# A change to a kernel

A Trainium2 kernel in Tile. Each change is traced through the code before it is run; then its result is given, and at the end why.

## The reference

~~~python
import numpy as np
import jax
import jax.numpy as jnp
def _softmax(x, axis=-1):
    return jax.nn.softmax(x, axis=axis)
def _gelu(x):
    return jax.nn.gelu(x, approximate=True)
def _silu(x):
    return jax.nn.silu(x)
def _sigmoid(x):
    return jax.nn.sigmoid(x)
def _layernorm(x, axis=-1, eps=1e-05):
    m = jnp.mean(x, axis=axis, keepdims=True)
    v = jnp.var(x, axis=axis, keepdims=True)
    return (x - m) / jnp.sqrt(v + eps)
def _scatter_add(tgt, idx, src, axis=0):
    return tgt.at[idx].add(src)
def _segment_sum(src, seg, n):
    return jax.ops.segment_sum(src, seg, n)
kernel_name = 'mk_pixart_seq_d1_seqx_r2_67aa4b'
def setup_inputs(seed: int=0):
    np.random.seed(seed)
    _w = jnp.asarray
    def _rec_inputs():
        import jax
        import jax.numpy as jnp
        _rk = jax.random.key(seed)
        x = -0.0003929 + 0.9999 * jax.random.normal(jax.random.fold_in(_rk, 1), (16, 1024, 512), jnp.float32)
        _lenS = 1024 - jax.random.randint(jax.random.fold_in(_rk, 7), (16,), 0, max(1, 1024 // 4) + 1, jnp.int32)
        _lenS2 = 64 - jax.random.randint(jax.random.fold_in(_rk, 8), (16,), 0, max(1, 64 // 4) + 1, jnp.int32)
        _ctx_1024P = jax.random.normal(jax.random.fold_in(_rk, 11), (16, 16, 512), jnp.float32)
        _ctx_1024c = jax.random.dirichlet(jax.random.fold_in(_rk, 511), 0.3 * jnp.ones((16,), jnp.float32), (16, 64))
        _ctx_1024t = jnp.einsum('bsk,bkd->bsd', _ctx_1024c, _ctx_1024P)
        _ctx_1024t = _ctx_1024t * jax.lax.rsqrt(jnp.mean(jnp.square(_ctx_1024t)) + 1e-12) * 0.953939
        ctx_1024 = -1.39393e-06 + 0.999914 * (_ctx_1024t + 0.3 * jax.random.normal(jax.random.fold_in(_rk, 611), (16, 64, 512), jnp.float32))
        cond_1024 = -0.00920427 + 1.00102 * jax.random.normal(jax.random.fold_in(_rk, 12), (16, 512), jnp.float32)
        return (x, ctx_1024, cond_1024)
    x, ctx_1024, cond_1024 = _rec_inputs()
    def _L0_xcond_setup():
        import jax, jax.numpy as jnp
        import numpy as np
        EPS = 1e-05
        def _ada_ln(x, c, W_ss, b_ss):
            mu = jnp.mean(x, axis=-1, keepdims=True)
            var = jnp.mean((x - mu) ** 2, axis=-1, keepdims=True)
            h = (x - mu) / jnp.sqrt(var + EPS)
            ss = jax.nn.silu(c) @ W_ss + b_ss
            scale, bias = jnp.split(ss, 2, axis=-1)
            return (1.0 + scale)[:, None, :] * h + bias[:, None, :]
        key = jax.random.key(seed)
        ks = jax.random.split(key, 12)
        B, Lq, Lkv, H = (8, 1024, 256, 512)
        s = 0.02
        return {'x_q': jax.random.normal(ks[0], (B, Lq, H), jnp.float32), 'x_kv': jax.random.normal(ks[1], (B, Lkv, H), jnp.float32), 't_vec': jax.random.normal(ks[2], (B, H), jnp.float32), 'Wq': jax.random.normal(ks[3], (H, H), jnp.float32) * s, 'bq': jnp.zeros((H,), jnp.float32), 'Wkv': jax.random.normal(ks[4], (H, 2 * H), jnp.float32) * s, 'bkv': jnp.zeros((2 * H,), jnp.float32), 'Wp': jax.random.normal(ks[5], (H, H), jnp.float32) * s, 'bp': jnp.zeros((H,), jnp.float32), 'Wss_q': jax.random.normal(ks[6], (H, 2 * H), jnp.float32) * s, 'bss_q': jnp.zeros((2 * H,), jnp.float32), 'Wss_kv': jax.random.normal(ks[7], (H, 2 * H), jnp.float32) * s, 'bss_kv': jnp.zeros((2 * H,), jnp.float32)}
    _L0_xcond_all = _L0_xcond_setup()
    _L0_xcond_in = {k: v for k, v in _L0_xcond_all.items() if k in ('Wq', 'bq', 'Wkv', 'bkv', 'Wp', 'bp', 'Wss_q', 'bss_q', 'Wss_kv', 'bss_kv')}
    del _L0_xcond_all
    return {'x': x, 'ctx_1024': ctx_1024, 'cond_1024': cond_1024, 'L0_xcond_Wq': _L0_xcond_in['Wq'], 'L0_xcond_bq': _L0_xcond_in['bq'], 'L0_xcond_Wkv': _L0_xcond_in['Wkv'], 'L0_xcond_bkv': _L0_xcond_in['bkv'], 'L0_xcond_Wp': _L0_xcond_in['Wp'], 'L0_xcond_bp': _L0_xcond_in['bp'], 'L0_xcond_Wss_q': _L0_xcond_in['Wss_q'], 'L0_xcond_bss_q': _L0_xcond_in['bss_q'], 'L0_xcond_Wss_kv': _L0_xcond_in['Wss_kv'], 'L0_xcond_bss_kv': _L0_xcond_in['bss_kv']}
def reference(x, ctx_1024, cond_1024, L0_xcond_Wq, L0_xcond_bq, L0_xcond_Wkv, L0_xcond_bkv, L0_xcond_Wp, L0_xcond_bp, L0_xcond_Wss_q, L0_xcond_bss_q, L0_xcond_Wss_kv, L0_xcond_bss_kv):
    import jax
    import jax.numpy as jnp
    def _L0_xcond_ref(x_q, x_kv, t_vec, Wq, bq, Wkv, bkv, Wp, bp, Wss_q, bss_q, Wss_kv, bss_kv):
        import jax, jax.numpy as jnp
        import numpy as np
        EPS = 1e-05
        def _ada_ln(x, c, W_ss, b_ss):
            mu = jnp.mean(x, axis=-1, keepdims=True)
            var = jnp.mean((x - mu) ** 2, axis=-1, keepdims=True)
            h = (x - mu) / jnp.sqrt(var + EPS)
            ss = jax.nn.silu(c) @ W_ss + b_ss
            scale, bias = jnp.split(ss, 2, axis=-1)
            return (1.0 + scale)[:, None, :] * h + bias[:, None, :]
        B, Lq, H = x_q.shape
        Lkv = x_kv.shape[1]
        nh = 16
        dh = H // nh
        xq = _ada_ln(x_q, t_vec, Wss_q, bss_q)
        xkv = _ada_ln(x_kv, t_vec, Wss_kv, bss_kv)
        q = (xq @ Wq + bq).reshape(B, Lq, nh, dh)
        kv = (xkv @ Wkv + bkv).reshape(B, Lkv, 2, nh, dh)
        k = kv[:, :, 0]
        v = kv[:, :, 1]
        scores = jnp.einsum('bqhd,bkhd->bhqk', q, k) / jnp.sqrt(jnp.float32(dh))
        attn = jax.nn.softmax(scores, axis=-1)
        out = jnp.einsum('bhqk,bkhd->bqhd', attn, v).reshape(B, Lq, H)
        return x_q + (out @ Wp + bp)
    x = _L0_xcond_ref(x, ctx_1024, cond_1024, L0_xcond_Wq, L0_xcond_bq, L0_xcond_Wkv, L0_xcond_bkv, L0_xcond_Wp, L0_xcond_bp, L0_xcond_Wss_q, L0_xcond_bss_q, L0_xcond_Wss_kv, L0_xcond_bss_kv)
    return x
_drawn_inputs = setup_inputs
def setup_inputs(seed=0):
    import zlib
    import numpy as np
    out = dict(_drawn_inputs(seed))
    spreads = {'L0_xcond_bq': (0.0, 2.0),
     'L0_xcond_bkv': (0.0, 0.1),
     'L0_xcond_bp': (0.0, 0.1),
     'L0_xcond_bss_q': (0.0, 0.8),
     'L0_xcond_bss_kv': (0.0, 0.341)}
    factors = {'L0_xcond_Wq': 6.191, 'L0_xcond_Wss_q': 8.0}
    for name, (base, spread) in spreads.items():
        noise = np.random.default_rng([zlib.crc32(name.encode()), seed]).standard_normal(out[name].shape)
        drawn = base * np.exp(spread * noise) if base else spread * noise
        out[name] = jnp.asarray(drawn.astype(out[name].dtype))
    for name, factor in factors.items():
        out[name] = (out[name] * factor).astype(out[name].dtype)
    return out
~~~

## The kernel

This version passes the check below. Parts that the changes do not touch are left out, as marked.

~~~python
import math
from contextlib import ExitStack
import concourse.bass as bass
import concourse.tile as tile
from concourse import mybir
from concourse._compat import with_exitstack
from concourse.masks import make_identity
F32 = mybir.dt.float32
AF = mybir.ActivationFunctionType
ALU = mybir.AluOpType
AX = mybir.AxisListType
PSUM = bass.MemoryType.PSUM
P = 128
EPS = 1e-5
@with_exitstack
def cross_attention_block(
    ctx: ExitStack,
    tc: tile.TileContext,
    x: bass.AP,
    context: bass.AP,
    cond: bass.AP,
    w_q: bass.AP,
# ... lines 23 to 32 left out
):
    nc = tc.nc
    B, LQ, H = x.shape
    LKV = context.shape[1]
    NH = 16
    DH = H // NH
    NC = H // P
    HPC = P // DH
    TB = 512
    NT = TB // P
    BPB = LQ // TB
    NB = B * BPB
    NJ = TB // 32
    HK = LKV // 2
    SCALE = 1.0 / math.sqrt(DH)
    assert H == 512 and 2 * LKV == P and BPB == 2 and NC == 4 and HPC == 4 and B == 16
    const = ctx.enter_context(tc.tile_pool(name="const", bufs=1))
    xpool = ctx.enter_context(tc.tile_pool(name="xpool", bufs=2))
    hpool = ctx.enter_context(tc.tile_pool(name="hpool", bufs=1))
    qpool = ctx.enter_context(tc.tile_pool(name="qpool", bufs=2))
    big = ctx.enter_context(tc.tile_pool(name="big", bufs=1))
    rpool = ctx.enter_context(tc.tile_pool(name="rpool", bufs=1))
    opool = ctx.enter_context(tc.tile_pool(name="opool", bufs=1))
    kvpool = ctx.enter_context(tc.tile_pool(name="kvpool", bufs=1))
    wpool = ctx.enter_context(tc.tile_pool(name="wpool", bufs=1))
    dram = ctx.enter_context(tc.tile_pool(name="dram", bufs=2, space=bass.MemoryType.DRAM))
    small = ctx.enter_context(tc.tile_pool(name="small", bufs=3))
    ps_s = ctx.enter_context(tc.tile_pool(name="ps_s", bufs=2, space=PSUM))
    ps_m = ctx.enter_context(tc.tile_pool(name="ps_m", bufs=1, space=PSUM))
    ctx.enter_context(tc.manual_schedule())
    nc.scalar.preload_act_table_set("natural_log_exp_and_others")
    ring = [0, 1, 2, 3]
    def bank(name, k=None):
        if k is None:
            k = ring.pop(0)
            ring.append(k)
        return ps_m.tile([P, TB], F32, tag=f"mm{k}", name=name)
    early = opool.tile([P, NC, TB], F32, tag="ot", name="early").rearrange("p c n -> p (c n)")
    room = [0]
    def early_tile(p, n):
        room[0] += n
        return early[:p, room[0] - n : room[0]]
    c_sb = early_tile(B, H)
    nc.sync.dma_start(c_sb, cond)
    x_tiles, r_tiles = {}, {}
    def rows_of(a, i):
        b, s = divmod(i, BPB)
        return a[b, s * TB : (s + 1) * TB, :].rearrange("(t p) h -> p t h", p=P)
    GROUPS = {"A": 0, "B": 1}
    PER = B // len(GROUPS)
    def load_x(i):
        t = xpool.tile([P, NT, H], F32, tag="x", name=f"x_{i}")
        nc.sync.dma_start(t, context_rows(i) if i in GROUPS else rows_of(x, i))
        x_tiles[i] = t
    def context_rows(i):
        b = GROUPS[i] * PER
        rows = context[b : b + PER].rearrange("b k h -> (b k) h")
        return rows.rearrange("(t p) h -> p t h", p=P)
    def load_first(k):
        if k == 0:
            x_tiles["A"] = xpool.tile([P, NT, H], F32, tag="x", name="x_A")
        nc.sync.dma_start(x_tiles["A"][:, k, :], context_rows("A")[:, k, :])
    def load_residual(i):
        tag = "r" if i < NB - 1 else "x"
        r = xpool.tile([P, NT, H], F32, tag=tag, name=f"r_{i}")
        nc.sync.dma_start(r, rows_of(x, i))
        r_tiles[i] = r
    w_ss = {}
    SS_HOMES = {
# ... lines 102 to 106 left out
    def load_scale_shift(name, w, j):
        pool, tag = SS_HOMES[name, j]
        t = pool.tile([P, NC, H], F32, tag=tag, name=f"wss_{name}_{j}")
# ... lines 110 to 124 left out
    NBR = 6 * NC
    brow = [early_tile(2 * NC, P), early_tile(NBR - 2 * NC, P)]
    BIASES = (((b_ss_kv, 2 * NC),), ((b_ss_q, 2 * NC), (b_q, NC), (b_kv[0:H], NC)))
    def load_biases(k):
        at = 0
        for src, n in BIASES[k]:
            nc.sync.dma_start(brow[k][at : at + n, :], src.rearrange("(r f) -> r f", f=P))
            at += n
    w_k_sb = big.tile([P, NC, H], F32, tag="big3", name="w_k_sb")
    wv_sums = xpool.tile([P, 4, NC // 2, H // 2], F32, tag="r", name="wv_sums")
    w_v_sb = xpool.tile([P, NC, H], F32, tag="r", name="w_v_sb")
    def load_context_weights(j, m):
        t = (w_k_sb, w_v_sb)[j]
        half = H // 2
        at = j * H + m * half
        nc.sync.dma_start(
            t[:, :, m * half : (m + 1) * half],
            w_kv[:, at : at + half].rearrange("(c p) o -> p c o", p=P),
        )
    w_q_sb = const.tile([P, NC, H], F32, name="w_q_sb")
    def load_query_weights():
        nc.sync.dma_start(w_q_sb, w_q.rearrange("(c p) o -> p c o", p=P))
    b_v_sb = opool.tile([P, H], F32, tag="s1", name="b_v_sb")
    def load_value_bias():
        b = b_kv[H : 2 * H].rearrange("(o h) -> o h", o=1)
        nc.sync.dma_start(b_v_sb, b.to_broadcast([P, H]))
    b_p_sb = const.tile([P, H], F32, name="b_p_sb")
    w_p_sb = const.tile([P, NC, H], F32, name="w_p_sb")
    def load_projection_bias():
        nc.sync.dma_start(b_p_sb, b_p.rearrange("(o h) -> o h", o=1).to_broadcast([P, H]))
    def load_projection():
        nc.sync.dma_start(w_p_sb, w_p.rearrange("(c p) o -> p c o", p=P))
# ... lines 157 to 159 left out
    ident = const.tile([P, P], F32, name="ident")
    make_identity(nc, ident)
    eps_sb = const.tile([P, 1], F32, name="eps_sb")
    nc.vector.memset(eps_sb, EPS)
    ln_half = const.tile([P, 1], F32, name="ln_half")
    nc.vector.memset(ln_half, -math.log(2.0))
    BW = 32
    WARM = 34
# ... lines 168 to 180 left out
    bias_t = const.tile([P, NBR], F32, name="bias_t")
    bq_t = bias_t[:, 4 * NC : 5 * NC]
    bk_t = bias_t[:, 5 * NC : 6 * NC]
    def biases(k):
        n = (2 * NC, 4 * NC)[k]
        pb = bank("pb", 1)
        nc.tensor.transpose(pb[:, :n], brow[k], ident[:n, :n])
        if k == 0:
            nc.vector.tensor_copy(bias_t[:, 2 * NC : 4 * NC], pb[:, :n])
        else:
            nc.vector.tensor_copy(bias_t[:, : 2 * NC], pb[:, : 2 * NC])
            nc.vector.tensor_copy(bias_t[:, 4 * NC :], pb[:, 2 * NC : n])
        at = 2 * NC if k == 0 else 0
        nc.vector.tensor_scalar_add(bias_t[:, at : at + NC], bias_t[:, at : at + NC], 1.0)
    ss, pss_tiles = {}, {}
    spares = {}
    def spare(name, half):
        if half == 0:
            spares[name] = ps_s.tile([P, 2, TB], F32, tag="s", name=name)
        return spares[name][:, half, :]
# ... lines 201 to 215 left out
    def scale_shift_taken(name, h, n=1):
        ssr[name, h] = early_tile(P, n * P)
        nc.vector.tensor_copy(ssr[name, h], pss_tiles[name][0][:, h * P : (h + n) * P])
    def scale_shift(name, off, h, n=1):
        rows = ssr.pop((name, h))
        pst = pss_tiles[name][1]
        if h == 0:
            ss[name] = const.tile([P, 2 * NC, BW], F32, name=f"ss_{name}")
# ... lines 224 to 237 left out
    def row_stats(mv, r):
        bs = small.tile([P, 6], F32, tag="bs", name="bs")
        nc.vector.bn_stats(bs, r)
        nc.vector.bn_aggr(mv, bs)
    def rstd_of(mv, n, apart):
        rstd = small.tile([P, 2, NT], F32, tag="rstdq", name="rstdq")[:, :, :n]
        work = small.tile([P, 4, NT], F32, tag="workq", name="workq")[:, :, :n]
# ... lines 245 to 264 left out
    def q_stats(i, ts=range(NT)):
        if ts[0] == 0:
            q_mv[i] = small.tile([P, NT, 2], F32, tag="mvq", name=f"mvq_{i}")
        for t in ts:
            row_stats(q_mv[i][:, t, :], x_tiles[i][:, t, :])
    def q_scale(i):
        q_rstd[i] = rstd_of(q_mv.pop(i), NT, True)
    def first_scale(h):
        q_rstd["A", h] = rstd_of(q_mv["A"][:, 2 * h : 2 * h + 2, :], 2, False)
    def normalise(dst, src, rstd, j):
        nc.scalar.activation(
            dst, src, AF.Identity, bias=rstd[:, 1, j : j + 1], scale=rstd[:, 0, j : j + 1]
        )
    def hidden(i, ts):
        for t in ts:
            row = x_tiles[i][:, t, :]
            rstd, k = (q_rstd["A", t // 2], t % 2) if i == "A" else (q_rstd[i], t)
            if i == "A" and t % 2 == 0:
                nc.vector.tensor_scalar(
                    row, row, rstd[:, 0, k : k + 1], rstd[:, 1, k : k + 1], ALU.mult, ALU.add
                )
            else:
                normalise(row, row, rstd, k)
    def residual(i, ts=range(NT)):
        for t in ts:
            nc.gpsimd.tensor_add(r_tiles[i][:, t, :], r_tiles[i][:, t, :], b_p_sb)
    k_tiles, v_tiles = {}, {}
    xt_tiles, qt_tiles, ht_tiles = {}, {}, {}
    def turn(i, ts):
        if ts[0] == 0:
            ht_tiles[i] = hpool.tile([P, 4, NC, NT, 32], F32, tag="ht", name=f"ht_{i}")
        for t in ts:
            nc.vector.transpose(
                ht_tiles[i][:, :, :, t, :].rearrange("p k c b -> p c k b"),
                x_tiles[i][:, t, :].rearrange("p (c k b) -> p c k b", c=NC, k=4),
            )
        if ts[-1] == NT - 1:
            x_tiles.pop(i)
    def features_tile(i):
        if i in GROUPS:
            pool, tag = (big, "big0") if i == "A" else (qpool, "vb")
            t = pool.tile([P, NC, TB], F32, tag=tag, name=f"xk_{i}", bufs=1)
        else:
            t = qpool.tile([P, 4, NC, NT * 32], F32, tag="xt", name=f"xt_{i}")
        xt_tiles[i] = t
        return t
    def move(i, two=False):
        ht = ht_tiles.pop(i)
        xt = features_tile(i)
        for k in range(4):
            for g in range(4):
                (nc.gpsimd if two and g % 2 else nc.sync).dma_start(
                    xt[32 * k : 32 * k + 32, g],
                    ht[32 * g : 32 * g + 32, k].rearrange("p c t b -> p c (t b)"),
                )
    def turned_features(i, t):
        if t == 0:
            features_tile(i)
        if t < 2:
            spares[i, t] = ps_s.tile([P, 2, TB], F32, tag="s", name=f"pxk_{i}_{t}")
        turned[i, t] = spares[i, t % 2][:, t // 2, :]
        for c in range(NC):
            nc.tensor.transpose(
                turned[i, t][:, c * P : (c + 1) * P], x_tiles[i][:, t, c * P : (c + 1) * P], ident
            )
# ... lines 330 to 345 left out
    def turned_products():
        features_tile(0)
        pxt.extend(spare(f"pxt_{c // 2}", c % 2) for c in range(NC))
        for t in range(NT):
            for c in range(NC):
                nc.tensor.transpose(
                    pxt[c][:, t * P : (t + 1) * P], x_tiles[0][:, t, c * P : (c + 1) * P], ident
                )
        x_tiles.pop(0)
    def turned_scaled(c):
        nc.scalar.activation(
            xt_tiles[0][:, :, c].rearrange("p g (t b) -> p t g b", t=NT),
            pxt[c].rearrange("p (t g b) -> p t g b", t=NT, g=4),
            AF.Identity,
            scale=ss["q"][:, c, 0:1],
            bias=ss["q"][:, NC + c, 0:1],
        )
    def scale_features(i, cs=range(NC)):
        xt, b = xt_tiles[i], i // BPB
        for c in cs:
            nc.scalar.activation(
                xt[:, :, c, :],
                xt[:, :, c, :],
                AF.Identity,
                scale=ss["q"][:, c, b : b + 1],
                bias=ss["q"][:, NC + c, b : b + 1],
            )
    HO, HT, HC = H // 2, TB // 2, NC // 2
    wsums, xsums = {}, {}
    def column_half(w, m, k):
        return w[:, k * HC : (k + 1) * HC, m * HO : (m + 1) * HO]
    def column_sums(name, w, tile_, steps=range(4), eng=nc.gpsimd):
        t = wsums[name] = tile_
        for k in steps:
            a, b, op = (
                (column_half(w, 1, 0), column_half(w, 1, 1), ALU.add),
                (t[:, 0], column_half(w, 0, 0), ALU.subtract),
                (column_half(w, 0, 0), column_half(w, 1, 0), ALU.subtract),
                (column_half(w, 0, 1), t[:, 1], ALU.subtract),
            )[k]
            eng.tensor_tensor(t[:, k], a, b, op)
    def feature_half(i, k, n):
        if i in GROUPS:
            return xt_tiles[i][:, k * HC : (k + 1) * HC, n * HT : (n + 1) * HT]
        return xt_tiles[i][:, 2 * n : 2 * n + 2, k * HC : (k + 1) * HC, :]
    def feature_sums(i, eng=nc.gpsimd, steps=range(4)):
        if i in GROUPS:
            if i not in xsums:
                pool, tag = (big, "big1") if i == "A" else (opool, "ot")
                xsums[i] = pool.tile([P, 4, HC, HT], F32, tag=tag, name=f"xk_sums_{i}")
        else:
            if "q" not in xsums:
                xsums["q"] = qpool.tile([P, 4, 2, HC, P], F32, tag="wq", name="xt_sums")
            xsums[i] = xsums["q"]
        t = xsums[i]
        b12 = feature_half(i, 0, 1)
        for k in steps:
            dst, a, b = (
                (t[:, 0], feature_half(i, 1, 1), b12),
                (b12, b12, feature_half(i, 0, 0)),
                (t[:, 1], feature_half(i, 1, 1), b12),
                (t[:, 2], feature_half(i, 1, 0), t[:, 1]),
            )[k]
            eng.tensor_tensor(dst, a, b, ALU.subtract)
    CONTEXT_BANKS = {
# ... lines 411 to 416 left out
    def operands(i, name, n):
        w, ws, t = {"q": w_q_sb, "k": w_k_sb, "v": w_v_sb}[name], wsums.get(name), xsums.get(i)
        return {
            1: lambda: (column_half(w, 0, 0), feature_half(i, 0, 0)),
            2: lambda: (column_half(w, 0, 1), feature_half(i, 1, 0)),
            3: lambda: (ws[:, 3], feature_half(i, 1, 1)),
            4: lambda: (column_half(w, 1, 1), t[:, 2]),
            5: lambda: (ws[:, 0], feature_half(i, 0, 1)),
            6: lambda: (ws[:, 1], t[:, 1]),
            7: lambda: (ws[:, 2], t[:, 0]),
        }[n]()
# ... lines 428 to 452 left out
    def seed(i, name, banks):
        qa[name, 1] = bank(f"p{name}_{i}_2", banks[1])
        nc.scalar.copy(qa[name, 1], qa[name, 0])
    OUTS = {1: (0, 0, 0), 2: (1, 0, 0), 6: (0, 1, 0), 7: (1, 1, 1), 3: (0, 0, 1)}
    ADDS = {2: (1, 0, 0), 5: (0, 1, 1), 4: (1, 1, 0)}
    def query_product(i, n):
        seven(i, "q", n, (0, 1))
    def query_seed(i):
        seed(i, "q", (0, 1))
    def places(dst, name, h, k, o):
        pq = qa[name, k][:, o % 2 * HT : (o % 2 + 1) * HT]
        dst = dst[:, o, :].rearrange("p (t g b) -> p g t b", t=NT, g=4)
        return (
            pq.rearrange("p (g t b) -> p g t b", g=2, t=NT),
            dst[:, 2 * h : 2 * h + 2],
        )
    def query_out(i, n):
        k, m, h = OUTS[n]
        if n == 2:
            qt_tiles[i] = qpool.tile([P, NC, TB], F32, tag="qt", name=f"qt_{i}", bufs=1)
        for o in (2 * m, 2 * m + 1):
            src, dst = places(qt_tiles[i], "q", h, k, o)
            nc.scalar.activation(dst, src, AF.Identity, bias=bq_t[:, o : o + 1])
    def query_added(i, n):
        k, m, h = ADDS[n]
        for o in (2, 3):
            src, dst = places(qt_tiles[i], "q", h, k, o)
            nc.vector.tensor_tensor(dst, src, dst, ALU.add)
    K_all = {g: kvpool.tile([P, NC, TB], F32, tag=f"K{g}", name=f"K_{g}") for g in GROUPS}
    V_all = {g: kvpool.tile([P, PER, 2, P], F32, tag=f"V{g}", name=f"V_{g}") for g in GROUPS}
    for g, at in GROUPS.items():
# ... lines 484 to 486 left out
    def key_out(i, n):
        k, m, h = OUTS[n]
        for o in (2 * m, 2 * m + 1):
            src = qa["k", k][:, o % 2 * HT : (o % 2 + 1) * HT]
            dst = K_all[i][:, o, h * HT : (h + 1) * HT]
            nc.scalar.activation(dst, src, AF.Identity, bias=bk_t[:, o : o + 1])
    def key_added(i, n):
        k, m, h = ADDS[n]
        src = qa["k", k].rearrange("p (o n) -> p o n", o=2)
        dst = K_all[i][:, 2 * m : 2 * m + 2, h * HT : (h + 1) * HT]
        nc.vector.tensor_tensor(dst, src, dst, ALU.add)
    stages = {}
    def value_places(i, m, h, k):
        if i not in stages:
            stages[i] = wpool.tile([P, NT, H], F32, tag="WT", name=f"stage_{i}")
        dst = stages[i][:, 2 * h : 2 * h + 2, m * HO : (m + 1) * HO]
        return qa["v", k].rearrange("p (t f) -> p t f", t=2), dst
    def value_out(i, n):
        k, m, h = OUTS[n]
        src, dst = value_places(i, m, h, k)
        b = b_v_sb[:, m * HO : (m + 1) * HO]
        nc.vector.tensor_tensor(dst, src, b.unsqueeze(1).to_broadcast([P, 2, HO]), ALU.add)
    def value_added(i, n):
        k, m, h = ADDS[n]
        src, dst = value_places(i, m, h, k)
        nc.vector.tensor_tensor(dst, src, dst, ALU.add)
    def value_move(i, m):
        for c in (2 * m, 2 * m + 1):
            for j in range(2):
                for z in range(2):
                    at = j * LKV + z * HK
                    nc.sync.dma_start(
                        V_all[i][32 * c : 32 * c + 32, j::2, z, :],
                        stages[i][at : at + HK, :, c * P : (c + 1) * P],
                    )
    def context_product(i, name, n):
        seven(i, name, n, CONTEXT_BANKS[i, name])
    def context_out(i, name, n):
        if i != "A" and n == 1:
            seed(i, name, CONTEXT_BANKS[i, name])
        elif n in OUTS and (i, n) != ("A", 2):
            (key_out if name == "k" else value_out)(i, n)
        else:
            (key_added if name == "k" else value_added)(i, n)
    s_tiles, m_tiles = {}, {}
    s_banks = {}
    def score_products(i, z):
        kt, qt = k_tiles[i // BPB], qt_tiles[i]
        pss = [ps_s.tile([P, 2, TB], F32, tag="s", name=f"ps_{i}_{z}_{e}") for e in range(2)]
# ... lines 536 to 545 left out
        if z == 0:
            m_tiles[i] = small.tile([P, 2, HPC, NJ], F32, tag="m2", name=f"m2_{i}")
# ... lines 548 to 551 left out
        s_tiles[i, z] = pool.tile([P, HPC, TB], F32, tag=tag, name=f"s_{i}_{z}")
        s_banks[i, z] = pss
    def maximum(i, z, e):
        nc.vector.tensor_reduce(
            m_tiles[i][:, z, 2 * e : 2 * e + 2, :],
            s_banks[i, z][e].rearrange("p r (j a) -> p r j a", a=32),
            AX.X,
            ALU.max,
            apply_transpose=True,
        )
    def copied(i, z, e):
        nc.scalar.copy(s_tiles[i, z][:, 2 * e : 2 * e + 2, :], s_banks[i, z][e])
    def scores(i, z, crossed=False):
        score_products(i, z)
        maximum(i, z, 0)
        copied(i, z, 1 if crossed else 0)
        maximum(i, z, 1)
        copied(i, z, 0 if crossed else 1)
    def both(dst, src, op):
        nc.vector.tensor_reduce(dst, src.rearrange("p z r j -> p (r j) z"), AX.X, op)
    def spread(i, src, name, other=False):
        if other:
            t = qpool.tile([P, 4, NC, NT * 32], F32, tag="xt", name=name)
            t = t.rearrange("p g c n -> p (g c n)")
        else:
            t = rpool.tile([P, HPC * TB], F32, tag="spread", name=name)
        nc.vector.transpose(t, src.unsqueeze(2).to_broadcast([P, HPC * NJ, 32]))
        return t.rearrange("p (r q) -> p r q", r=HPC)
    mb_tiles = {}
    def maxima(i):
        m = small.tile([P, HPC * NJ], F32, tag="m", name=f"m_{i}")
        both(m, m_tiles.pop(i), ALU.max)
        mb_tiles[i] = spread(i, m, f"mb_{i}", other=i == NB - 1)
    def subtract(i, eng=nc.gpsimd, zs=(0, 1)):
        for z in zs:
            eng.tensor_tensor(s_tiles[i, z], s_tiles[i, z], mb_tiles[i], ALU.subtract)
    l_tiles = {}
    def weights(i, z):
        p = s_tiles[i, z]
        nc.scalar.activation(p, p, AF.Exp, scale=SCALE)
    def sums(i, z):
        if z == 0:
            l_tiles[i] = small.tile([P, 2, HPC, NJ], F32, tag="l2", name=f"l2_{i}", bufs=1)
        nc.vector.tensor_reduce(
            l_tiles[i][:, z],
            s_tiles[i, z].rearrange("p r (j a) -> p r j a", a=32),
            AX.X,
            ALU.add,
            apply_transpose=True,
        )
    vb_tiles = {}
    def inverse(i):
        v = small.tile([P, HPC * NJ], F32, tag="v", name=f"v_{i}")
        both(v, l_tiles.pop(i), ALU.add)
        nc.vector.reciprocal(v, v)
        vb_tiles[i] = spread(i, v, f"vb_{i}", other=i == NB - 1)
    def divide(i, eng=nc.gpsimd):
        vb = vb_tiles.pop(i)
        for z in range(2):
            eng.tensor_tensor(s_tiles[i, z], s_tiles[i, z], vb, ALU.mult)
    sum_tiles, lt_tiles, vt_rows = {}, {}, {}
    def total(i):
        pool, tag = (xpool, "x") if i == NB - 2 else (big, f"big{(i + 1) % 2 * 2}")
        t = pool.tile([P, HPC, TB], F32, tag=tag, name=f"sum_{i}")
        nc.gpsimd.tensor_tensor(t, s_tiles[i, 0], s_tiles[i, 1], ALU.add)
        sum_tiles[i] = t
    def row_total(i):
        lt_tiles[i] = small.tile([P, HPC, NJ], F32, tag="lt", name=f"lt_{i}")
        nc.vector.tensor_reduce(
            lt_tiles[i],
            sum_tiles.pop(i).rearrange("p r (j a) -> p r j a", a=32),
            AX.X,
            ALU.add,
            apply_transpose=True,
        )
    def halves_total(i):
        lt_tiles[i] = small.tile([P, HPC, NJ], F32, tag="lt", name=f"lt_{i}")
        both(lt_tiles[i].rearrange("p r j -> p (r j)"), l_tiles.pop(i), ALU.add)
    def inverse_rows(i):
        lt = lt_tiles.pop(i)
        nc.vector.reciprocal(lt, lt)
        v = small.tile([P, NC, NJ], F32, tag="vr", name=f"vr_{i}")
        d = dram.tile([NC, 32, HPC, NJ], F32, tag="lt", name=f"ltd_{i}")
        nc.sync.dma_start(d.rearrange("c a r j -> (c a) r j"), lt)
        for r in range(HPC):
            nc.sync.dma_start(v[32 * r : 32 * r + 32], d[:, :, r, :].rearrange("c a j -> a c j"))
        vt_rows[i] = v
    def spread_rows(i):
        v = vt_rows.pop(i).rearrange("p c j -> p (c j)")
        t = qpool.tile([P, NC, TB], F32, tag="vb", name=f"vb_{i}", bufs=1)
        nc.vector.transpose(
            t.rearrange("p c q -> p (c q)"), v.unsqueeze(2).to_broadcast([P, NC * NJ, 32])
        )
        vb_tiles[i] = t
    def divided(i):
        vb = vb_tiles.pop(i)
        pool, tag = (big, "big2") if i == NB - 2 else (opool, "ot")
        ot = pool.tile([P, NC, TB], F32, tag=tag, name=f"ot_{i}")
        ot_tiles[i] = ot
        po = po_tiles.pop(i)
        for e in range(len(po)):
            if len(po) == NC:
                nc.vector.tensor_tensor(ot[:, e, :], po[e], vb[:, e, :], ALU.mult)
                if e < 2:
                    biased(i + 1, 2 + e)
            else:
                cs = slice(2 * e, 2 * e + 2)
                nc.vector.tensor_tensor(ot[:, cs, :], po[e], vb[:, cs, :], ALU.mult)
    po_tiles, ot_tiles = {}, {}
    def mix(i, apart=True, ks=(None,) * NC):
        vt = v_tiles[i // BPB]
        if apart:
            pairs = [ps_s.tile([P, 2, TB], F32, tag="s", name=f"po_{i}_{e}") for e in range(2)]
            po = [pairs[c // 2][:, c % 2, :] for c in range(NC)]
            po_tiles[i] = pairs
        else:
            po = [bank(f"po_{i}_{c}", ks[c]) for c in range(NC)]
            po_tiles[i] = po
        for z in range(2):
            p = s_tiles.pop((i, z))
            for c in range(NC):
                rows = slice(32 * c, 32 * c + 32)
                for r in range(HPC):
                    nc.tensor.matmul(
                        po[c][32 * r : 32 * r + 32, :],
                        lhsT=vt[rows, z, 32 * r : 32 * r + 32],
                        rhs=p[rows, r, :],
                        start=(z == 0),
                        stop=(z == 1),
                    )
    def mixed(i, es=(0, 1)):
        if es[0] == 0:
            if i == NB - 2:
                ot = hpool.tile([P, 4, NC, NT, 32], F32, tag="ht", name=f"ot_{i}")
                ot_tiles[i] = ot.rearrange("p k c t b -> p k (c t b)")
            else:
                ot_tiles[i] = opool.tile([P, NC, TB], F32, tag="ot", name=f"ot_{i}")
        n = NC // len(po_tiles[i])
        for e in es:
            for c in range(2 * e, 2 * e + 2, n):
                dst = ot_tiles[i][:, c : c + n, :] if n > 1 else ot_tiles[i][:, c, :]
                nc.scalar.copy(dst, po_tiles[i][c // n])
    pp_tiles = {}
    def project(i, t, later=False):
        pp = bank(f"pp_{i}_{t}")
        for c in range(NC):
            nc.tensor.matmul(
                pp,
                lhsT=ot_tiles[i][:, c, t * P : (t + 1) * P],
                rhs=w_p_sb[:, c, :],
                start=(c == 0),
                stop=(c == NC - 1),
            )
        pp_tiles[i, t] = pp
        if not later:
            projected(i, t)
    def projected(i, t):
        r = r_tiles[i]
        nc.vector.tensor_add(r[:, t, :], pp_tiles.pop((i, t)), r[:, t, :])
        nc.sync.dma_start(rows_of(out, i)[:, t, :], r[:, t, :])
        if t == NT - 1:
            r_tiles.pop(i)
    wt = {}
    def half_weights(k, o):
        return w_p_sb[:, k * HC : (k + 1) * HC, o * HO : (o + 1) * HO]
    def weight_sums(k):
        tt = nc.gpsimd.tensor_tensor
        if k == 0:
            wt[0] = wpool.tile([P, 4, HC, HO], F32, tag="WT", name="WT")
        WT = wt[0]
        if k == 0:
            tt(WT[:, 0], half_weights(0, 1), half_weights(1, 1), ALU.add)
        elif k == 1:
            tt(WT[:, 1], WT[:, 0], half_weights(0, 0), ALU.subtract)
        elif k == 2:
            tt(WT[:, 2], half_weights(0, 0), half_weights(0, 1), ALU.subtract)
        else:
            tt(WT[:, 3], half_weights(1, 0), WT[:, 1], ALU.subtract)
    b_first, b_second = b_p_sb[:, :HO], b_p_sb[:, HO:]
    b_diff = const.tile([P, HO], F32, name="b_diff")
    acc = {}
    def acc_bank(i, n):
        if n == 2 and i >= NB - 2:
            return 1 if i == NB - 2 else 3
        return (2 if n in (1, 6, 5, 3) else 3) - (2 if i == NB - 1 else 0)
    def biased(i, k):
        b = b_first if k == 2 else b_diff
        k = acc_bank(i, 1 if k == 2 else 7)
        acc[k] = bank(f"pp_{i}_{k}", k)
        b = b.unsqueeze(1).to_broadcast([P, 2, HO])
        nc.scalar.copy(acc[k].rearrange("p (t h) -> p t h", t=2), b)
    s1_tiles, s2_tiles, s4_tiles = {}, {}, {}
    def half_rows(i, m, k):
        return ot_tiles[i][:, k * HC : (k + 1) * HC, m * HT : (m + 1) * HT]
    def row_sums(i, n):
        tt = nc.gpsimd.tensor_tensor
        if n == 0:
            s1_tiles[i] = opool.tile([P, HC, HT], F32, tag="s1", name=f"s1_{i}")
            tt(s1_tiles[i], half_rows(i, 1, 0), half_rows(i, 0, 0), ALU.subtract)
            tt(half_rows(i, 1, 0), half_rows(i, 1, 1), half_rows(i, 1, 0), ALU.subtract)
        else:
            s2_tiles[i] = opool.tile([P, HC, HT], F32, tag="s2", name=f"s2_{i}")
            tt(s2_tiles[i], half_rows(i, 1, 1), s1_tiles[i], ALU.subtract)
            s4 = half_rows(i, 0, 1)
            if i == NB - 1:
                s4 = rpool.tile([P, HPC * TB], F32, tag="spread", name="s4")
                s4 = s4[:, : HC * HT].rearrange("p (c n) -> p c n", c=HC)
            s4_tiles[i] = s4
            tt(s4, half_rows(i, 0, 1), s2_tiles[i], ALU.subtract)
    def product(i, n):
        rows, cols = {
            1: (lambda: half_rows(i, 0, 0), lambda: half_weights(0, 0)),
            2: (lambda: half_rows(i, 0, 1), lambda: half_weights(1, 0)),
            3: (lambda: half_rows(i, 1, 1), lambda: wt[0][:, 3]),
            4: (lambda: s4_tiles.pop(i), lambda: half_weights(1, 1)),
            5: (lambda: s1_tiles.pop(i), lambda: wt[0][:, 0]),
            6: (lambda: s2_tiles.pop(i), lambda: wt[0][:, 1]),
            7: (lambda: half_rows(i, 1, 0), lambda: wt[0][:, 2]),
        }[n]
        rows, cols = rows(), cols()
        k = acc_bank(i, n)
        if n == 2:
            acc[k] = bank(f"pp_{i}_{n}", k)
        for t in range(2):
            for c in range(HC):
                nc.tensor.matmul(
                    acc[k][:, t * HO : (t + 1) * HO],
                    lhsT=rows[:, c, t * P : (t + 1) * P],
                    rhs=cols[:, c, :],
                    start=n == 2 and t == 0 and c == 0,
                    stop=c == HC - 1,
                    skip_group_check=True,
                )
    def added(i, n):
        m, o = {1: (0, 0), 2: (0, 0), 6: (0, 1), 7: (1, 1), 5: (1, 1), 4: (0, 1), 3: (1, 0)}[n]
        r = r_tiles[i][:, 2 * m : 2 * m + 2, o * HO : (o + 1) * HO]
        k = acc_bank(i, n)
        a = acc[k].rearrange("p (t h) -> p t h", t=2)
        if i == NB - 1:
            for ts in ((0,), (1,)) if n == 3 else ((0, 1),):
                ts = slice(ts[0], ts[-1] + 1)
                nc.vector.tensor_add(r[:, ts, :], a[:, ts, :], r[:, ts, :])
                if n in (2, 3, 4, 5):
                    dst = rows_of(out, i)[:, 2 * m : 2 * m + 2, o * HO : (o + 1) * HO]
                    nc.sync.dma_start(dst[:, ts, :], r[:, ts, :])
            return
        nc.vector.tensor_add(r, a, r)
        if n in (3, 4):
            nc.sync.dma_start(
                rows_of(out, i)[:, 2 * m : 2 * m + 2, :], r_tiles[i][:, 2 * m : 2 * m + 2, :]
            )
    w_k_sums = big.tile([P, 4, HC, HO], F32, tag="big2", name="w_k_sums")
    w_q_sums = qpool.tile([P, 4, HC, HO], F32, tag="wq", name="w_q_sums")
    warm = bank("warm", 1)
    for _ in range(WARM):
        nc.tensor.transpose(warm[:, :P], ident, ident)
    idle = bank("idle", 0)
    def keep_busy(n):
        for _ in range(n):
            nc.tensor.transpose(idle[:, :P], ident, ident)
# ... lines 812 to 1043 left out
    subtract(0, zs=(0,))
# ... lines 1045 to 1062 left out
    subtract(0, zs=(1,))
# ... lines 1064 to 1108 left out
    context_product("B", "v", 4)
    mix(0)
    q_stats(5, (0,))
    turn(4, (0,))
# ... lines 1113 to 1115 left out
    context_out("B", "v", 3)
    subtract(1, zs=(1,))
    subtract(1, zs=(0,))
    spread_rows(0)
    scale_features(3, (0,))
    query_seed(2)
    query_product(2, 2)
    query_product(2, 6)
    biased(0, 2)
    context_out("B", "v", 4)
    hidden(4, (3,))
# ... lines 1127 to 1196 left out
    q_stats(6, (3,))
    subtract(2, zs=(0,))
    query_product(3, 6)
    subtract(2, zs=(1,))
    added(0, 5)
    product(0, 3)
# ... lines 1203 to 1205 left out
    spread_rows(1)
# ... lines 1207 to 1213 left out
    query_product(3, 7)
    divided(1)
    query_product(3, 5)
    q_stats(6, (1,))
# ... lines 1218 to 1249 left out
    for i in range(3, NB - 2):
# ... lines 1251 to 1260 left out
        maxima(i)
        subtract(i)
        product(b, 4)
        if i < NB - 3:
            hidden(i + 3, (0, 1, 2))
        query_product(n, 2)
        query_out(n, 2)
        product(b, 3)
        spread_rows(a)
        if i < NB - 3:
            hidden(i + 3, (3,))
        added(b, 4)
        added(b, 3)
        biased(a, 2)
        load_residual(i)
        mix(a)
        divided(a)
        row_sums(a, 0)
        query_product(n, 6)
        weights(i, 0)
# ... lines 1281 to 1316 left out
        inverse_rows(i)
        if i + 3 < NB:
            move(i + 3)
        if i + 4 < NB:
            q_scale(i + 4)
    y, z = NB - 2, NB - 1
    ring[:] = [1, 0]
    scores(y, 0, crossed=True)
    query_product(z, 1)
    query_seed(z)
# ... lines 1327 to 1338 left out
    query_out(z, 7)
    subtract(y)
    product(y - 2, 4)
    query_product(z, 4)
    query_added(z, 5)
    added(y - 2, 5)
    spread_rows(y - 1)
    query_added(z, 4)
    weights(y, 0)
    added(y - 2, 4)
    query_product(z, 3)
    product(y - 2, 3)
    added(y - 2, 3)
    query_out(z, 3)
    weights(y, 1)
    scores(z, 0, crossed=True)
    total(y)
    mix(y - 1, apart=False, ks=(2, 3, 1, 0))
    residual(y - 1)
    divided(y - 1)
    scores(z, 1)
    row_total(y)
    project(y - 1, 0)
    inverse_rows(y)
    maxima(z)
    project(y - 1, 1)
    project(y - 1, 2, later=True)
    subtract(z)
    load_residual(y)
    spread_rows(y)
    projected(y - 1, 2)
    weights(z, 0)
    mix(y)
    weights(z, 1)
    project(y - 1, 3, later=True)
    divided(y)
    row_sums(y, 0)
    product(y, 1)
    sums(z, 0)
    product(y, 2)
    added(y, 1)
    sums(z, 1)
    halves_total(z)
    mix(z)
    inverse_rows(z)
    projected(y - 1, 3)
    row_sums(y, 1)
    product(y, 6)
    added(y, 2)
# ... lines 1388 to 1390 left out
    added(y, 7)
    biased(z, 2)
    product(y, 4)
    added(y, 5)
    product(y, 3)
    spread_rows(z)
    divided(z)
    row_sums(z, 0)
    product(z, 1)
    biased(z, 3)
    added(y, 3)
    added(y, 4)
    row_sums(z, 1)
    product(z, 2)
    added(z, 1)
# ... lines 1406 to 1416 left out
_INS = [
# ... lines 1418 to 1431 left out
_OUTS = [((16, 1024, 512), "float32")]
def kernel(**inputs):
# ... lines 1434 to 1440 left out
    for name in _INS:
        a = _np.ascontiguousarray(inputs[name])
        arrays[f"in_{name}_dram"] = a
        args.append(nc.dram_tensor(f"in_{name}_dram", a.shape, _mybir.dt.from_np(a.dtype), kind="ExternalInput").ap())
    for i, (shape, dtype) in enumerate(_OUTS):
        dt = _mybir.dt.from_np(_np.dtype(dtype))
        args.append(nc.dram_tensor(f"out_{i}_dram", shape, dt, kind="ExternalOutput").ap())
# ... lines 1448 to 1452 left out
~~~

## The check

Each version is built for the chip and then run in the instruction-level simulator with its race detector on. The run must end, and the outputs must be finite and agree with the reference within bounds. A version can fail by a data race, a semaphore race, a deadlock, NaN or inf, wrong values, a read of memory that it has not written, or a refusal by the build. The simulator fills memory that was never written with NaN and refuses most reads of bytes that still belong to an earlier tile. Tile gives a tile its slot at its first write; tiles of one tag take their slots in the order in which the code first writes them, while other ready work may be reordered; a deadlock over slots is found when the kernel is built. The race detector takes semaphore waits and drains, with what follows from them, as order. Queue order serves between TensorE's matmuls and transposes, except in the row-tile case below; on another engine it does not order a compute instruction's write after an earlier compute instruction's read, whatever the distance. It also counts as data races, when nothing orders them, two engines on one PSUM bank and 32-partition quadrant, reads included; two matmuls from different row tiles of one tiling mode into one bank and quadrant; and two Pool instructions in which different Q7 cores both read or both write the same 16 partitions, the cores being counted from each operand's start partition. A wait on an engine's compute instruction covers its earlier compute instructions. Most reads of SBUF or PSUM bytes last written under another tensor's name are refused, padding included.

## Change 1, to the kernel above

~~~diff
--- before.py
+++ after.py
@@ -285,9 +285,6 @@
                 )
             else:
                 normalise(row, row, rstd, k)
-    def residual(i, ts=range(NT)):
-        for t in ts:
-            nc.gpsimd.tensor_add(r_tiles[i][:, t, :], r_tiles[i][:, t, :], b_p_sb)
     k_tiles, v_tiles = {}, {}
     xt_tiles, qt_tiles, ht_tiles = {}, {}, {}
     def turn(i, ts):
@@ -590,7 +587,7 @@
         p = s_tiles[i, z]
         nc.scalar.activation(p, p, AF.Exp, scale=SCALE)
     def sums(i, z):
-        if z == 0:
+        if i not in l_tiles:
             l_tiles[i] = small.tile([P, 2, HPC, NJ], F32, tag="l2", name=f"l2_{i}", bufs=1)
         nc.vector.tensor_reduce(
             l_tiles[i][:, z],
@@ -609,7 +606,7 @@
         vb = vb_tiles.pop(i)
         for z in range(2):
             eng.tensor_tensor(s_tiles[i, z], s_tiles[i, z], vb, ALU.mult)
-    sum_tiles, lt_tiles, vt_rows = {}, {}, {}
+    sum_tiles, lt_tiles = {}, {}
     def total(i):
         pool, tag = (xpool, "x") if i == NB - 2 else (big, f"big{(i + 1) % 2 * 2}")
         t = pool.tile([P, HPC, TB], F32, tag=tag, name=f"sum_{i}")
@@ -628,35 +625,30 @@
         lt_tiles[i] = small.tile([P, HPC, NJ], F32, tag="lt", name=f"lt_{i}")
         both(lt_tiles[i].rearrange("p r j -> p (r j)"), l_tiles.pop(i), ALU.add)
     def inverse_rows(i):
-        lt = lt_tiles.pop(i)
+        lt = lt_tiles.pop(i).rearrange("p r j -> p (r j)")
         nc.vector.reciprocal(lt, lt)
-        v = small.tile([P, NC, NJ], F32, tag="vr", name=f"vr_{i}")
-        d = dram.tile([NC, 32, HPC, NJ], F32, tag="lt", name=f"ltd_{i}")
-        nc.sync.dma_start(d.rearrange("c a r j -> (c a) r j"), lt)
+        turned_lt = small.tile([P, 2, 32], F32, tag="vr", name=f"vr_{i}")
+        nc.vector.transpose(turned_lt.rearrange("p h a -> p (h a)"), lt)
+        d = dram.tile([2, NC, 32, 32], F32, tag="lt", name=f"ltd_{i}")
+        nc.sync.dma_start(d.rearrange("h c x a -> (c x) h a"), turned_lt)
+        t = qpool.tile([P, NC, TB], F32, tag="vb", name=f"vb_{i}", bufs=1)
         for r in range(HPC):
-            nc.sync.dma_start(v[32 * r : 32 * r + 32], d[:, :, r, :].rearrange("c a j -> a c j"))
-        vt_rows[i] = v
-    def spread_rows(i):
-        v = vt_rows.pop(i).rearrange("p c j -> p (c j)")
-        t = qpool.tile([P, NC, TB], F32, tag="vb", name=f"vb_{i}", bufs=1)
-        nc.vector.transpose(
-            t.rearrange("p c q -> p (c q)"), v.unsqueeze(2).to_broadcast([P, NC * NJ, 32])
-        )
+            row = d[r // 2].rearrange("c (r j) a -> r c (j a)", r=2)[r % 2]
+            nc.sync.dma_start(
+                t[32 * r : 32 * r + 32], row.unsqueeze(0).to_broadcast([32, NC, TB])
+            )
         vb_tiles[i] = t
-    def divided(i):
-        vb = vb_tiles.pop(i)
-        pool, tag = (big, "big2") if i == NB - 2 else (opool, "ot")
-        ot = pool.tile([P, NC, TB], F32, tag=tag, name=f"ot_{i}")
-        ot_tiles[i] = ot
-        po = po_tiles.pop(i)
-        for e in range(len(po)):
-            if len(po) == NC:
-                nc.vector.tensor_tensor(ot[:, e, :], po[e], vb[:, e, :], ALU.mult)
-                if e < 2:
-                    biased(i + 1, 2 + e)
-            else:
-                cs = slice(2 * e, 2 * e + 2)
-                nc.vector.tensor_tensor(ot[:, cs, :], po[e], vb[:, cs, :], ALU.mult)
+    def divided(i, es=range(NC)):
+        if i not in ot_tiles:
+            pool, tag = (big, "big2") if i == NB - 2 else (opool, "ot")
+            ot_tiles[i] = pool.tile([P, NC, TB], F32, tag=tag, name=f"ot_{i}")
+        ot, po, vb = ot_tiles[i], po_tiles[i], vb_tiles[i]
+        n = NC // len(po)
+        for e in es:
+            if e < len(po):
+                cs = slice(n * e, n * e + n)
+                dst, by = (ot[:, cs, :], vb[:, cs, :]) if n > 1 else (ot[:, e, :], vb[:, e, :])
+                nc.vector.tensor_tensor(dst, po[e], by, ALU.mult)
     po_tiles, ot_tiles = {}, {}
     def mix(i, apart=True, ks=(None,) * NC):
         vt = v_tiles[i // BPB]
@@ -679,38 +671,6 @@
                         start=(z == 0),
                         stop=(z == 1),
                     )
-    def mixed(i, es=(0, 1)):
-        if es[0] == 0:
-            if i == NB - 2:
-                ot = hpool.tile([P, 4, NC, NT, 32], F32, tag="ht", name=f"ot_{i}")
-                ot_tiles[i] = ot.rearrange("p k c t b -> p k (c t b)")
-            else:
-                ot_tiles[i] = opool.tile([P, NC, TB], F32, tag="ot", name=f"ot_{i}")
-        n = NC // len(po_tiles[i])
-        for e in es:
-            for c in range(2 * e, 2 * e + 2, n):
-                dst = ot_tiles[i][:, c : c + n, :] if n > 1 else ot_tiles[i][:, c, :]
-                nc.scalar.copy(dst, po_tiles[i][c // n])
-    pp_tiles = {}
-    def project(i, t, later=False):
-        pp = bank(f"pp_{i}_{t}")
-        for c in range(NC):
-            nc.tensor.matmul(
-                pp,
-                lhsT=ot_tiles[i][:, c, t * P : (t + 1) * P],
-                rhs=w_p_sb[:, c, :],
-                start=(c == 0),
-                stop=(c == NC - 1),
-            )
-        pp_tiles[i, t] = pp
-        if not later:
-            projected(i, t)
-    def projected(i, t):
-        r = r_tiles[i]
-        nc.vector.tensor_add(r[:, t, :], pp_tiles.pop((i, t)), r[:, t, :])
-        nc.sync.dma_start(rows_of(out, i)[:, t, :], r[:, t, :])
-        if t == NT - 1:
-            r_tiles.pop(i)
     wt = {}
     def half_weights(k, o):
         return w_p_sb[:, k * HC : (k + 1) * HC, o * HO : (o + 1) * HO]
@@ -731,15 +691,19 @@
     b_diff = const.tile([P, HO], F32, name="b_diff")
     acc = {}
     def acc_bank(i, n):
+        if i == NB - 3:
+            return 1 if n in (1, 6, 5, 3) else 0
         if n == 2 and i >= NB - 2:
             return 1 if i == NB - 2 else 3
         return (2 if n in (1, 6, 5, 3) else 3) - (2 if i == NB - 1 else 0)
+    def products_of(i, n):
+        return i, (n if n == 2 else 1 if n in (1, 6, 5, 3) else 7)
     def biased(i, k):
         b = b_first if k == 2 else b_diff
-        k = acc_bank(i, 1 if k == 2 else 7)
-        acc[k] = bank(f"pp_{i}_{k}", k)
+        n = 1 if k == 2 else 7
+        t = acc[products_of(i, n)] = bank(f"pp_{i}_{n}", acc_bank(i, n))
         b = b.unsqueeze(1).to_broadcast([P, 2, HO])
-        nc.scalar.copy(acc[k].rearrange("p (t h) -> p t h", t=2), b)
+        nc.scalar.copy(t.rearrange("p (t h) -> p t h", t=2), b)
     s1_tiles, s2_tiles, s4_tiles = {}, {}, {}
     def half_rows(i, m, k):
         return ot_tiles[i][:, k * HC : (k + 1) * HC, m * HT : (m + 1) * HT]
@@ -769,13 +733,12 @@
             7: (lambda: half_rows(i, 1, 0), lambda: wt[0][:, 2]),
         }[n]
         rows, cols = rows(), cols()
-        k = acc_bank(i, n)
         if n == 2:
-            acc[k] = bank(f"pp_{i}_{n}", k)
+            acc[products_of(i, n)] = bank(f"pp_{i}_{n}", acc_bank(i, n))
         for t in range(2):
             for c in range(HC):
                 nc.tensor.matmul(
-                    acc[k][:, t * HO : (t + 1) * HO],
+                    acc[products_of(i, n)][:, t * HO : (t + 1) * HO],
                     lhsT=rows[:, c, t * P : (t + 1) * P],
                     rhs=cols[:, c, :],
                     start=n == 2 and t == 0 and c == 0,
@@ -785,8 +748,7 @@
     def added(i, n):
         m, o = {1: (0, 0), 2: (0, 0), 6: (0, 1), 7: (1, 1), 5: (1, 1), 4: (0, 1), 3: (1, 0)}[n]
         r = r_tiles[i][:, 2 * m : 2 * m + 2, o * HO : (o + 1) * HO]
-        k = acc_bank(i, n)
-        a = acc[k].rearrange("p (t h) -> p t h", t=2)
+        a = acc[products_of(i, n)].rearrange("p (t h) -> p t h", t=2)
         if i == NB - 1:
             for ts in ((0,), (1,)) if n == 3 else ((0, 1),):
                 ts = slice(ts[0], ts[-1] + 1)
@@ -1116,7 +1078,6 @@
     context_out("B", "v", 3)
     subtract(1, zs=(1,))
     subtract(1, zs=(0,))
-    spread_rows(0)
     scale_features(3, (0,))
     query_seed(2)
     query_product(2, 2)
@@ -1203,7 +1164,6 @@
     feature_sums(3, nc.gpsimd, (3,))
     turn(5, (0,))
     scale_features(4, (2,))
-    spread_rows(1)
     added(0, 4)
     turn(5, (1,))
     added(0, 3)
@@ -1266,7 +1226,6 @@
         query_product(n, 2)
         query_out(n, 2)
         product(b, 3)
-        spread_rows(a)
         if i < NB - 3:
             hidden(i + 3, (3,))
         added(b, 4)
@@ -1320,7 +1279,7 @@
         if i + 4 < NB:
             q_scale(i + 4)
     y, z = NB - 2, NB - 1
-    ring[:] = [1, 0]
+    w = y - 1
     scores(y, 0, crossed=True)
     query_product(z, 1)
     query_seed(z)
@@ -1342,7 +1301,6 @@
     query_product(z, 4)
     query_added(z, 5)
     added(y - 2, 5)
-    spread_rows(y - 1)
     query_added(z, 4)
     weights(y, 0)
     added(y - 2, 4)
@@ -1353,35 +1311,51 @@
     weights(y, 1)
     scores(z, 0, crossed=True)
     total(y)
-    mix(y - 1, apart=False, ks=(2, 3, 1, 0))
-    residual(y - 1)
-    divided(y - 1)
+    mix(w, apart=False, ks=(1, 0, 2, 3))
+    divided(w, (0,))
+    biased(w, 2)
+    divided(w, (1,))
+    divided(w, (2,))
+    divided(w, (3,))
+    row_sums(w, 0)
+    biased(y, 2)
     scores(z, 1)
     row_total(y)
-    project(y - 1, 0)
+    product(w, 1)
+    product(w, 2)
     inverse_rows(y)
     maxima(z)
-    project(y - 1, 1)
-    project(y - 1, 2, later=True)
-    subtract(z)
+    row_sums(w, 1)
+    added(w, 1)
+    subtract(z, nc.vector, (1,))
+    subtract(z, nc.gpsimd, (0,))
+    added(w, 2)
+    biased(w, 3)
+    product(w, 6)
+    added(w, 6)
+    product(w, 7)
+    added(w, 7)
+    product(w, 5)
     load_residual(y)
-    spread_rows(y)
-    projected(y - 1, 2)
+    weights(z, 1)
+    mix(y)
+    product(w, 4)
     weights(z, 0)
-    mix(y)
-    weights(z, 1)
-    project(y - 1, 3, later=True)
     divided(y)
+    biased(y, 3)
+    added(w, 5)
+    product(w, 3)
     row_sums(y, 0)
+    added(w, 4)
     product(y, 1)
+    sums(z, 1)
+    product(y, 2)
+    added(w, 3)
     sums(z, 0)
-    product(y, 2)
     added(y, 1)
-    sums(z, 1)
     halves_total(z)
     mix(z)
     inverse_rows(z)
-    projected(y - 1, 3)
     row_sums(y, 1)
     product(y, 6)
     added(y, 2)
@@ -1393,7 +1367,6 @@
     product(y, 4)
     added(y, 5)
     product(y, 3)
-    spread_rows(z)
     divided(z)
     row_sums(z, 0)
     product(z, 1)
~~~

### Trace

1. Hunks in order.
- `residual` removed (GpSimd add of `b_p_sb` into `r_tiles`).
- `sums`: the `l2` tile is made at the first call for `i`, whichever `z`.
- `vt_rows` dropped.
- `inverse_rows`: VectorE transpose of `lt` [128, 64] into tag `vr` [128, 2, 32]; DRAM tile [2, 4, 32, 32]; four broadcast DMAs into tag `vb` (bufs=1). `spread_rows` removed. `divided` takes `es`, no longer pops, no longer calls `biased`.
- `mixed`, `project`, `projected` removed.
- `acc_bank` for i = 29: banks 1 and 0. `acc` keyed by `products_of`.
- `product`, `added`: new keys.
- Four `spread_rows` calls and `ring[:] = [1, 0]` removed.
- Tail: w = 29, y = 30, z = 31; w uses the seven products.

2. Layout of `inverse_rows`. The old DMA `"c a r j -> (c a) r j"` gives `lt` partition 32c+a, free 16r+j. The Trainium skill (VectorE: DVE Perf Modes) says this transpose works on 32×32 blocks. So `turned_lt[32c+x, h, a] = lt[32c+a, 32h+x]`, and 32h+x = 16r+j gives r = 2h + x//16, j = x%16. The store makes `d[h, c, x, a]`. `d[r // 2].rearrange("c (r j) a -> r c (j a)", r=2)[r % 2]` yields [c, 32j+a], strides 32 and 1, mergeable. Old result: `t[32r+x, c, 32j+a] = lt[32c+a, r, j]`. For r = 3, c = 2, q = 37: j = 1, a = 5, d[1, 2, 17, 5] = lt[69, 49], and 49 = 16·3+1. The layouts agree. Only the source repeats; each destination element is named once, and all of `d` and `vb` is written.

3. Slot of `vb`. The first write moves from `spread_rows(i)` to `inverse_rows(i)`. Is the previous holder read after it in the code? Loop: `divided(a)` precedes `inverse_rows(i)` in the same trip; last trip i = 29 makes `vb_29`. Tail: `divided(w)` precedes `inverse_rows(y)`, `divided(y)` precedes `inverse_rows(z)`. The prologue places of `inverse_rows(0..2)` and the readers of `xk_B` (same tag) are left out. Their position against `inverse_rows(0)` cannot be traced, and a cycle through the sync queue there is an open risk.

4. `biased` calls lost from `divided`. The old call ran only under `len(po) == NC`. Printed `mix(0)`, `mix(a)`, `mix(y)`, `mix(z)` use the default `apart=True`, two pairs. Only `mix(y - 1, apart=False, ...)` reached it, giving `biased(y, 2)` and `biased(y, 3)`; both are now explicit. With two pairs, n = 2 and e = 0, 1 cover all four chunks.

5. Keys against banks. For i below `NB - 2`, old `acc[3]` held product 2's tile, then `biased(i, 3)`'s tile. If `added(i, 2)` followed `biased(i, 3)` there, the old code would have read the wrong tile, so it precedes; the new keys (i, 2) and (i, 7) name the same tiles. Group 1 maps likewise.

6. Removed helpers. The printed tail holds no further call to `residual`, `project` or `spread_rows`. `load_residual(i)` in trip 29 loads `r_29`; its bias now comes from `biased(w, 2)` and `biased(w, 3)`. A fourth prologue `spread_rows(2)` is not needed: trip 3 spread `a`, the block before i. Calls in left-out lines cannot be checked; banks in `seven` come from explicit tuples.

7. PSUM slots of the mm tags in the tail, one slot per tag.
- mm1: po_29_0 (read by `divided(w, (0,))`), then pp_29_1 (`biased(w, 2)`, last read `added(w, 3)`). But `product(y, 2)` allocates `acc_bank(y, 2)` = 1, and it stands before `added(w, 3)` in the code. Is this a deadlock? The matmul waits for the release by `added(w, 3)` on VectorE. That needs `product(w, 3)`, earlier on TensorE. VectorE work just ahead of it: `added(w, 4)`, `sums(z, 1)`, `divided(y)`, `added(w, 5)`; none needs `product(y, 2)`. ScalarE `weights(z, ·)` and GpSimd `row_sums(y, 0)` do not either. No cycle; the old tail had the same shape with `projected(y - 1, 3)`, but the argument is the dependence list above.
- mm0: po_29_1, pp_29_2 (`product(w, 2)`, `added(w, 2)`), pp_29_7 (`biased(w, 3)` to `added(w, 4)`), then z's tile.
- mm2: po_29_2, then `biased(y, 2)` after `divided(w, (2,))`. mm3: po_29_3, then `biased(y, 3)`.
- `biased(z, 3)` takes bank 1 after `added(y, 2)`.

8. Written-bits. Seeded groups run with `start` false. The Trainium skill (PSUM — Partial Sum Buffer) says a matmul without the first flag adds where the bit is set, and ScalarE writes leave the bits alone. Bank 1 before `biased(w, 2)`: `mix` writes each quadrant r, all 512 columns, start at z = 0: bits set. Bank 0 before `biased(w, 3)`: `product(w, 2)` starts at t = 0, c = 0, clearing the bank on four quadrants; t = 1 overwrites columns 256–511 and sets them. Banks 2 and 3 come from `mix(w)`. Banks 0 and 1 for z come from fully written tiles. Every seed is accumulated onto.

9. Product order for w. Group 1: 1, added, 6, added, 5, added, 3, added; group 7: 7, added, 4, added; product 2 alone. Bias: quadrant (0,0) gets b_first; (0,1) gets b_first from 6 and `b_diff` from 4; (1,1) from 7 and 5; (1,0) b_first from 3. Each read precedes the next product in the code, and Tile orders them as accesses of one tile. `product(w, 2)` reads `half_rows(w, 0, 1)` before `row_sums(w, 1)` overwrites it. Stores: `added(w, 4)` sends rows 0–1 after 1, 2, 6, 4; `added(w, 3)` sends rows 2–3 after 7, 5, 3.

10. SBUF slots newly used by w. `s1_29` is read by `product(w, 5)` before `row_sums(y, 0)`; `s2_29` by `product(w, 6)` before `row_sums(y, 1)`. `ot_29` (tag `ot`) ends at `product(w, 3)`, before `divided(z)`; `ot_30` sits in `big2`. `r_30` takes the slot of `r_28`, finished at `added(y - 2, 3)`; `r_29` holds the other. PSUM tag `s`: `mix(y)` follows `scores(z, 1)`, `mix(z)` follows `divided(y)`.

11. Swapped halves of z. `sums(z, 1)` makes `l2_31`, `sums(z, 0)` fills the rest before `halves_total(z)`. `subtract(z, nc.vector, (1,))` has three SBUF operands starting at partition 0; both subtracts only read `mb_31`. Each precedes its `weights`. SBUF use does not grow: `vr` stays 64 floats.

12. Weighing. No printed line gives a fault. The riskiest new access is the early DMA write of `vb`, closed in loop and tail by `divided(...)` standing before the next `inverse_rows`, and open only in the left-out prologue; next is `product(y, 2)` on bank 1, closed by `added(w, 3)` not depending on it. If a failure comes, a slot deadlock is the likeliest. The forecast is a pass.

Verdict before the run: it passes the check (chance of passing: 77 in 100).

### Result

The version passed the check.

## Why change 1 passed

A near version gave wrong values:

~~~text
output 0 (16, 1024, 512): relative error 2.451e-02 (under 2e-2 is asked for); farthest at (14, 781, 511): -2.6802420616149902 for -1.2515140771865845
~~~

From that version to this one (the hunks that bear on the fault; 8 others are left out):

~~~diff
--- before.py
+++ after.py
@@ -1351,6 +1344,6 @@
     divided(y)
     biased(y, 3)
+    added(w, 5)
     product(w, 3)
-    added(w, 5)
     row_sums(y, 0)
     added(w, 4)
~~~

The fragile place is the new tail for w = 29, where products 1, 6, 5 and 3 accumulate into one tile: `products_of` maps all four to `(i, 1)`, and `start=n == 2 and t == 0 and c == 0` is false for them. The rule comes from the code: each `added(w, n)` takes the running sum, so it must stand after `product(w, n)` and before the group's next product. Tile orders accesses to the tile as written.

The lines that keep it right are `added(w, 5)` then `product(w, 3)`. The near version has them swapped, so `added(w, 5)` reads a sum that already holds product 3. Every access is ordered and finite, so only the values go wrong.

The message agrees. With BPB = 2, block 29 is batch 14, rows 512 to 1023. Row 781 is 269 into the block, t = 2, so m = 1; column 511 gives o = 1. `added` maps 5 to (1, 1). That quadrant is 256 × 256 elements, 1/128 of the output, and the relative error was 2.451e-02. The swap alone was not run, but the position points to it. The result settles nothing about a chip run.

The trace in hindsight. The forecast was right. Step 9 decided it: "5, added, 3, added" is the order the near version broke, though step 12 ranked `vb` and bank 1 as riskier.

Step 7 is false in "the old tail had the same shape with `projected(y - 1, 3)`": by the printed lines, `ring[:] = [1, 0]` gives the four projections banks 1, 0, 1, 0, so that tile held mm0; mm1 was freed by `projected(y - 1, 2)` before `product(y, 2)`. Step 1 miscounts: the diff removes six `spread_rows` calls (for 0, 1, `a`, `y - 1`, `y` and `z`), not four. In step 6 a prologue `spread_rows(2)` would be the third, not the fourth.

Steps 3 and 6 rested on left-out lines (prologue calls, `a`, `seven`), step 9 on the unprinted write of `b_diff`. The pass settles the `vb` prologue cycle, the mm1 wait and leftover calls.

To carry over. When a schedule is rewritten around products that accumulate into one PSUM tile with partial sums read in between, list each group's products and reads in code order and check that every read falls after its own product and before the next. A misplaced read is still ordered by Tile and may show only as wrong values.
